# A change to a kernel

A Trainium2 kernel in Tile for eight cores. Each change is traced through the code before it is run; then its result is given, and at the end why.

## The inputs

From the reference program:

~~~python
kernel_name = 'mk_seq_preln_d1_jaxref_r8_a8c573'
_drawn_inputs = setup_float32
def setup_float32(seed: int=0):
    np.random.seed(seed)
    _w = jnp.asarray
    def _L0_attn_setup():
        import jax, jax.numpy as jnp
        import numpy as np
        B, T, E, H = (2, 256, 128, 16)
        D = E // H
        key = jax.random.key(0)
        k = jax.random.split(key, 6)
        return {'x': jax.random.normal(k[0], (B, T, E), dtype=jnp.float32), 'w_att_val': jax.random.normal(k[1], (H, D, D), dtype=jnp.float32) * (6.0 / D) ** 0.5, 'wv_w': jax.random.normal(k[2], (E, E), dtype=jnp.float32) * E ** (-0.5), 'wv_b': jnp.zeros((E,), dtype=jnp.float32), 'out_w': jax.random.normal(k[3], (E, E), dtype=jnp.float32) * E ** (-0.5), 'out_b': jnp.zeros((E,), dtype=jnp.float32)}
    _L0_attn_in = _L0_attn_setup()
    def _L0_ffn_setup():
        import jax, jax.numpy as jnp
        import numpy as np
        B, T, C, E, K, CAP, H = (8, 256, 128, 8, 2, 512, 512)
        key = jax.random.key(0)
        ks = jax.random.split(key, 6)
        s = 0.02
        return {'x': jax.random.normal(ks[0], (B, T, C), jnp.float32), 'rw1': s * jax.random.normal(ks[1], (C, H), jnp.float32), 'rb1': jnp.zeros((H,), jnp.float32), 'rw2': s * jax.random.normal(ks[2], (H, E), jnp.float32), 'rb2': jnp.zeros((E,), jnp.float32), 'ew1': s * jax.random.normal(ks[3], (E, C, H), jnp.float32), 'eb1': jnp.zeros((E, H), jnp.float32), 'ew2': s * jax.random.normal(ks[4], (E, H, C), jnp.float32), 'eb2': jnp.zeros((E, C), jnp.float32)}
    _L0_ffn_in = _L0_ffn_setup()
    _d = {'L0_attn_x': _L0_attn_in['x'], 'L0_attn_w_att_val': _L0_attn_in['w_att_val'], 'L0_attn_wv_w': _L0_attn_in['wv_w'], 'L0_attn_wv_b': _L0_attn_in['wv_b'], 'L0_attn_out_w': _L0_attn_in['out_w'], 'L0_attn_out_b': _L0_attn_in['out_b'], 'L0_ffn_rw1': _L0_ffn_in['rw1'], 'L0_ffn_rb1': _L0_ffn_in['rb1'], 'L0_ffn_rw2': _L0_ffn_in['rw2'], 'L0_ffn_rb2': _L0_ffn_in['rb2'], 'L0_ffn_ew1': _L0_ffn_in['ew1'], 'L0_ffn_eb1': _L0_ffn_in['eb1'], 'L0_ffn_ew2': _L0_ffn_in['ew2'], 'L0_ffn_eb2': _L0_ffn_in['eb2']}
    _x0 = _d['L0_attn_x']
    _d['L0_attn_x'] = jax.random.normal(jax.random.fold_in(jax.random.key(0), 1), (8, 512, 128), dtype=_x0.dtype)
    del _x0
    return _d
def setup_float32(seed=0):
    import zlib
    import numpy as np
    out = dict(_drawn_inputs(seed))
    spreads = {'L0_attn_wv_b': (0.0, 0.1),
     'L0_attn_out_b': (0.0, 0.1),
     'L0_ffn_rb1': (0.0, 0.1),
     'L0_ffn_rb2': (0.0, 0.1),
     'L0_ffn_eb1': (0.0, 0.757),
     'L0_ffn_eb2': (0.0, 0.1)}
    factors = {'L0_ffn_ew1': 2.693}
    for name, (base, spread) in spreads.items():
        noise = np.random.default_rng([zlib.crc32(name.encode()), seed]).standard_normal(out[name].shape)
        drawn = base * np.exp(spread * noise) if base else spread * noise
        out[name] = jnp.asarray(drawn.astype(out[name].dtype))
    for name, factor in factors.items():
        out[name] = (out[name] * factor).astype(out[name].dtype)
    return out
def setup_inputs():
    return {k: jnp.asarray(v).astype(jnp.bfloat16) for k, v in setup_float32(0).items()}
~~~

## The kernel

This version passes the check below.

~~~python
import numpy as np
import ml_dtypes
import concourse.bass as bass
import concourse.tile as tile
from concourse import mybir
from concourse.replica_groups import get_dma_mask_from_physical
from concourse.libnrt import CoreAddress, logical_to_physical_core_id
BF = mybir.dt.bfloat16
F32 = mybir.dt.float32
AF = mybir.ActivationFunctionType
OP = mybir.AluOpType
PSUM = bass.MemoryType.PSUM
def input_shard_spec():
    return {"L0_attn_x": (("core_a", "core_b", "hbm"), None, None)}
def kernel(tc, ins, outs):
    nc = tc.nc
    out = outs[0]
    x_d = ins["L0_attn_x"]
    NCH, NH, D, E, NE, HID = 4, 16, 8, 128, 8, 512
    cmat = np.zeros((128, 272), np.float32)
    cmat[:, 0:128] = np.eye(128)
    cmat[:, 128:256] = np.triu(np.ones((128, 128)), 1)
    cmat[:, 256:272] = np.kron(np.eye(16), np.ones((8, 1)))
    cmat_d = nc.inline_tensor(cmat.astype(ml_dtypes.bfloat16), name="cmat")
    rk = np.zeros((8, 8, 128), np.float32)
    for p in range(8):
        rk[p, :p, :] = 1.0
    rk_d = nc.inline_tensor(rk, name="rankmask")
    LIMIT = 75.0
    SCALE = 1.0 / float(np.sqrt(8.0))
    groups = [list(range(8))]
    with (
        tc.tile_pool(name="const", bufs=1) as cp,
        tc.tile_pool(name="pp", bufs=20) as pp,
        tc.tile_pool(name="hp", bufs=4) as hp,
        tc.tile_pool(name="wk", bufs=2) as wk,
        tc.tile_pool(name="sc", bufs=5, space=PSUM) as scp,
        tc.tile_pool(name="zp", bufs=1, space=PSUM) as zp,
        tc.tile_pool(name="mp", bufs=1, space=PSUM) as mp,
        tc.tile_pool(name="op", bufs=1, space=PSUM) as op_,
    ):
        xt = cp.tile([128, NCH, E], BF, name="xt")
        cm = cp.tile([128, 272], BF, name="cm")
        wbd = cp.tile([128, 4, 128], BF, name="wbd")
        wat = cp.tile([128, 8], BF, name="wat")
        wvn = cp.tile([128, 128], BF, name="wvn")
        won = cp.tile([128, 128], BF, name="won")
        wvb = cp.tile([128, 1], BF, name="wvb")
        outb = cp.tile([1, 128], BF, name="outb")
        rb2b = cp.tile([128, NE], BF, name="rb2b")
        wraw = cp.tile([128, 9, HID], BF, name="wraw")
        wlast = cp.tile([128, 9, HID], BF, name="wlast")
        w1 = cp.tile([128, 9, HID], BF, name="w1")
        w2 = cp.tile([128, NE, 4, E], BF, name="w2")
        rw2 = cp.tile([128, 4, NE], BF, name="rw2")
        b2b = cp.tile([128, NE, E], BF, name="b2b")
        rmask = cp.tile([8, 128], F32, name="rmask")
        ident, tri, blk = cm[:, 0:128], cm[:, 128:256], cm[:, 256:272]
        rw1_d, ew1_d = ins["L0_ffn_rw1"], ins["L0_ffn_ew1"]
        xpad = cp.tile([128, NCH, NH, 32], BF, name="xpad")
        nc.gpsimd.memset(wbd[:].bitcast(mybir.dt.uint32), 0)
        nc.gpsimd.memset(xpad[:].bitcast(mybir.dt.uint32), 0)
        nc.gpsimd.memset(xpad[:, :, :, 8:9], 1.0)
        nc.sync.dma_start(out=xt[:], in_=x_d.rearrange("b (p c) e -> p (b c) e", c=NCH))
        nc.scalar.dma_start(out=cm[:], in_=cmat_d[:])
        nc.scalar.dma_start(out=wvn[:], in_=ins["L0_attn_wv_w"][:, :])
        watt = ins["L0_attn_w_att_val"].rearrange("(g j) d e -> j d g e", j=4)
        for j in range(4):
            nc.sync.dma_start(out=wbd[32 * j:32 * j + 8, :, 32 * j:32 * j + 8], in_=watt[j])
        nc.sync.dma_start(out=wat[:], in_=ins["L0_attn_w_att_val"].rearrange("h d e -> (h d) e"))
        nc.sync.dma_start(out=won[:], in_=ins["L0_attn_out_w"][:, :])
        nc.sync.dma_start(out=wvb[:], in_=ins["L0_attn_wv_b"].rearrange("(p o) -> p o", o=1))
        nc.sync.dma_start(out=outb[:], in_=ins["L0_attn_out_b"].rearrange("(o e) -> o e", o=1))
        nc.sync.dma_start(out=wraw[:, 0, :], in_=rw1_d[:, :])
        nc.sync.dma_start(out=wlast[:, 0, :], in_=rw1_d[127:128, :].broadcast_to([128, HID]))
        nc.sync.dma_start(out=wraw[:, 1:9, :], in_=ew1_d.rearrange("e c h -> c e h"))
        nc.sync.dma_start(
            out=wlast[:, 1:9, :],
            in_=ew1_d[:, 127:128, :].rearrange("e c h -> c e h").broadcast_to([128, NE, HID]),
        )
        nc.sync.dma_start(out=rw2[:], in_=ins["L0_ffn_rw2"].rearrange("(j p) e -> p j e", p=128))
        nc.sync.dma_start(
            out=rb2b[:], in_=ins["L0_ffn_rb2"].rearrange("(o e) -> o e", o=1).broadcast_to([128, NE]))
        nc.sync.dma_start(out=w2[:], in_=ins["L0_ffn_ew2"].rearrange("e (j p) c -> p e j c", p=128))
        nc.sync.dma_start(
            out=b2b[:],
            in_=ins["L0_ffn_eb2"].rearrange("(o e) c -> o e c", o=1).broadcast_to([128, NE, E]),
        )
        nc.sync.dma_start(out=w1[127:128, 0, :], in_=ins["L0_ffn_rb1"].rearrange("(o h) -> o h", o=1))
        nc.sync.dma_start(out=w1[127:128, 1:9, :], in_=ins["L0_ffn_eb1"].rearrange("(o e) h -> o e h", o=1))
        pid = nc.sync.partition_id()
        nc.sync.dma_start(out=rmask[:], in_=rk_d[bass.ds(pid, 1)].rearrange("o r m -> (o r) m"))
        cnt_sb = cp.tile([1, 8], F32, name="cnt_sb")
        cnt_all = cp.tile([8, 8], F32, name="cnt_all")
        mine = [cp.tile([128, E], BF, name=f"mine{c}") for c in range(NCH)]
        fin = [cp.tile([128, 8, E], BF, name=f"fin{c}") for c in range(NCH)]
        dgs = [cp.tile([128, NE, 128], BF, name=f"dg{c}") for c in range(NCH)]
        ones_row = cp.tile([1, 128], BF, name="ones_row")
        ones_col = cp.tile([128, 1], BF, name="ones_col")
        eps = cp.tile([128, 1], F32, name="eps")
        vaug = cp.tile([128, NCH, NH, 9], BF, name="vaug")
        x2 = [cp.tile([128, 128], BF, name=f"x2_{i}") for i in range(2)]
        wz = cp.tile([128, 512], BF, name="wz")
        nc.vector.memset(wz[:], 0.0)
        nc.vector.memset(eps[:], 1e-5)
        mhalf = cp.tile([128, 1], F32, name="mhalf")
        nc.vector.memset(mhalf[:], -0.5)
        nc.vector.memset(ones_row[:], 1.0)
        nc.vector.memset(ones_col[:], 1.0)
        nc.gpsimd.memset(vaug[:, :, :, 8:9], 1.0)
        for i in range(2):
            nc.gpsimd.memset(x2[i][:, 127:128], 1.0)
        nc.scalar.preload_act_table_set("natural_log_exp_and_others")
        with tc.collective(replica_groups=groups, sems=5, shared_outs=[cnt_all[:]] + [f[:] for f in fin]) as cc, tc.manual_schedule():
            s_cnt, *s_fin = cc.sems
            st = wk.tile([128, NCH, 6], F32, name="st")
            mv = wk.tile([128, NCH, 2], F32, name="mv")
            for c in range(NCH):
                nc.vector.bn_stats(out=st[:, c, :], in_=xt[:, c, :])
            for c in range(NCH):
                nc.vector.bn_aggr(out=mv[:, c, :], in_=st[:, c, :])
            lnv = wk.tile([128, NCH], F32, name="lnv")
            rstd = wk.tile([128, NCH], F32, name="rstd")
            nc.scalar.activation(lnv[:], mv[:, :, 1], AF.Ln, bias=eps[:])
            nc.scalar.activation(rstd[:], lnv[:], AF.Exp, scale=-0.5)
            xn = cp.tile([128, NCH, E], BF, name="xn")
            for c in range(NCH):
                nc.vector.tensor_scalar(
                    out=xpad[:, c, :, 0:8], in0=xt[:, c, :].rearrange("p (h d) -> p h d", d=8),
                    scalar1=mv[:, c, 0:1], scalar2=rstd[:, c:c + 1], op0=OP.subtract, op1=OP.mult,
                )
            def norm_x(c):
                nc.vector.tensor_scalar(
                    out=xn[:, c, :], in0=xt[:, c, :], scalar1=mv[:, c, 0:1], scalar2=rstd[:, c:c + 1],
                    op0=OP.subtract, op1=OP.mult,
                )
            xg = cp.tile([128, 4, 512], BF, name="xg")
            xw = cp.tile([128, 4, 512], BF, name="xw")
            wvT = cp.tile([128, 128], BF, name="wvT")
            woT = cp.tile([128, 128], BF, name="woT")
            xT = cp.tile([128, 512], BF, name="xT")
            xres = cp.tile([128, NCH, E], F32, name="xres")
            cb = cp.tile([128, 128], F32, name="cb")
            x1 = cp.tile([128, NCH, E], F32, name="x1")
            x2T = cp.tile([128, NCH, 128], BF, name="x2T")
            yall = cp.tile([128, NCH, NE, E], BF, name="yall")
            mask = cp.tile([128, NCH, NE], BF, name="mask")
            gate = cp.tile([128, NCH, NE], F32, name="gate")
            lsa = cp.tile([128, NCH, NE], F32, name="lsa")
            mxa = cp.tile([128, NCH, NE], F32, name="mxa")
            ob = op_.tile([128, 512], F32, name="o")
            o_r = ob[:, 0:144].rearrange("p (h d) -> p h d", d=9)
            hop_a = ob[:, 144:208].bitcast(BF)
            hop_b = ob[:, 256:384]
            hop_c = ob[:, 384:392]
            def warm(n):
                t = mp.tile([128, 512], F32, name="m")
                for _ in range(n):
                    nc.tensor.matmul(t[:], lhsT=wz[:, 0:128], rhs=wz[:], start=True, stop=True)
            def group_t(g, t):
                for c in range(NCH):
                    nc.tensor.transpose(t[:, 128 * c:128 * c + 128], xpad[:, c, 4 * g:4 * g + 4, :], ident)
                nc.vector.tensor_copy(out=xg[:, g, :], in_=t)
            def xw_chunk(c, g0, g1, pool, name, act):
                t = pool.tile([128, 4, 128], F32, name=name)
                for g in range(g0, g1):
                    nc.tensor.matmul(
                        t[:, g, :], lhsT=wbd[:, g, :], rhs=xg[:, g, 128 * c:128 * c + 128], start=True, stop=True)
                gs, cs = slice(g0, g1), slice(128 * c, 128 * c + 128)
                if act:
                    nc.scalar.activation(xw[:, gs, cs], t[:, gs, :], AF.Copy)
                else:
                    nc.vector.tensor_copy(out=xw[:, gs, cs], in_=t[:, gs, :])
            pss, pts = {}, {}
            def burst(p, mid=None):
                c, g = divmod(p, 4)
                for j in range(4):
                    pss[4 * p + j] = scp.tile([128, 4, 128], F32, name="s")
                for js in ((0, 0), (1, 0), (2, 0), (0, 1), (1, 1), (2, 1), (0, 2), (1, 2), (2, 2), (3, 0),
                           (0, 3), (1, 3), (2, 3), (3, 1), (3, 2), (3, 3)):
                    j, s = js
                    if js == (3, 0) and mid:
                        mid()
                    nc.tensor.matmul(
                        pss[4 * p + j][:, s, :],
                        lhsT=xg[32 * j:32 * j + 32, g, 128 * s:128 * s + 128],
                        rhs=xw[32 * j:32 * j + 32, g, 128 * c:128 * c + 128],
                        start=True, stop=True,
                    )
            def expo(m):
                pt = pts[m] = pp.tile([128, 4, 128], BF, name="p")
                nc.scalar.activation(pt[:], pss.pop(m)[:], AF.Exp, scale=SCALE)
            def pv(m):
                h = m % 16
                pt = pts.pop(m)
                for s in range(4):
                    nc.tensor.matmul(
                        o_r[:, h, :], lhsT=pt[:, s, :], rhs=vaug[:, s, h, :], start=(s == 0), stop=(s == 3))
            wd = cp.tile([128, NH, 8], BF, name="wd")
            sq = cp.tile([128, 2, 512], BF, name="sq")
            nmax = cp.tile([16, 2], F32, name="nmax")
            ones16 = cp.tile([16, 1], F32, name="ones16")
            base = cp.tile([128, 1], F32, name="base")
            nc.gpsimd.memset(ones16[:], 1.0)
            nc.gpsimd.memset(base[:], float(np.exp(SCALE)))
            nc.gpsimd.tensor_tensor(
                out=wd[:], in0=wat[:].unsqueeze(1).broadcast_to([128, NH, 8]),
                in1=blk.unsqueeze(2).broadcast_to([128, NH, 8]), op=OP.mult)
            flag = cp.tile([1, 1], mybir.dt.int32, name="flag")
            flag_rv = []
            def check():
                nc.vector.tensor_tensor(out=sq[:, 0, :], in0=xT[:], in1=xT[:], op=OP.mult)
                t = zp.tile([128, 512], F32, name="z")
                nc.tensor.matmul(t[:], lhsT=wd[:].rearrange("p h d -> p (h d)"), rhs=xT[:], start=True, stop=True)
                nc.vector.tensor_copy(out=sq[:, 1, :], in_=t[:])
                nc.vector.tensor_tensor(out=sq[:, 1, :], in0=sq[:, 1, :], in1=sq[:, 1, :], op=OP.mult)
                yield
                for k in range(2):
                    t = (mp, zp)[k].tile([16, 512], F32, name="mz"[k])
                    nc.tensor.matmul(t[:], lhsT=blk, rhs=sq[:, k, :], start=True, stop=True)
                    nc.vector.reduce_max(out=nmax[:, k:k + 1], in_=t[:], axis=mybir.AxisListType.X)
                    yield
                over = wk.tile([16, 1], F32, name="over")
                nc.vector.tensor_scalar(
                    out=over[:], in0=nmax[:, 0:1], scalar1=nmax[:, 1:2], scalar2=(LIMIT / SCALE) ** 2,
                    op0=OP.mult, op1=OP.is_gt)
                t = mp.tile([1, 1], F32, name="m")
                nc.tensor.matmul(t[:], lhsT=over[:], rhs=ones16[:], start=True, stop=True)
                nc.vector.tensor_copy(out=flag[:], in_=t[:])
            def guard(chunks, redo, ring):
                if not flag_rv:
                    flag_rv.append(nc.values_load(flag[0:1, 0:1], engines=[
                        mybir.EngineType.PE, mybir.EngineType.DVE, mybir.EngineType.Pool]))
                with tc.If(flag_rv[0] != 0, preferred_fallthrough_block=True):
                    mxp = cp.tile([128, 4, 128], BF, name=f"mxp{chunks[0]}")
                    nc.vector.memset(mxp[:].bitcast(mybir.dt.uint32), 0)
                    n = 0
                    for c in chunks:
                        for g in range(4):
                            for j in range(4):
                                t = (mp, zp)[n % 2].tile([128, 512], F32, name="mz"[n % 2])
                                n += 1
                                nc.tensor.matmul(
                                    t[:], lhsT=xw[32 * j:32 * j + 32, g, 128 * c:128 * c + 128],
                                    rhs=xg[32 * j:32 * j + 32, g, :], start=True, stop=True)
                                nc.vector.reduce_max(
                                    out=mxp[:, g, 32 * j + 8:32 * j + 9], in_=t[:], axis=mybir.AxisListType.X)
                        t = mp.tile([128, 4, 128], BF, name="m")
                        for g in range(4):
                            nc.tensor.transpose(t[:, g, :], mxp[:, g, :], ident)
                        nc.vector.tensor_tensor(
                            out=xw[:, :, 128 * c:128 * c + 128], in0=xw[:, :, 128 * c:128 * c + 128], in1=t[:],
                            op=OP.subtract)
                    for m in ring + redo:
                        c, h = divmod(m, 16)
                        g, j = divmod(h, 4)
                        t = pss[m] if m in ring else (mp, zp)[m % 2].tile([128, 4, 128], F32, name="mz"[m % 2])
                        for s in range(4):
                            nc.tensor.matmul(
                                t[:, s, :], lhsT=xg[32 * j:32 * j + 32, g, 128 * s:128 * s + 128],
                                rhs=xw[32 * j:32 * j + 32, g, 128 * c:128 * c + 128], start=True, stop=True)
                        if m in redo:
                            sf = wk.tile([128, 512], F32, name="sf")
                            nc.vector.tensor_copy(out=sf[:], in_=t[:].rearrange("p s t -> p (s t)"))
                            nc.gpsimd.tensor_tensor(
                                out=pts[m][:].rearrange("p s t -> p (s t)"), in0=base[:].broadcast_to([128, 512]),
                                in1=sf[:], op=OP.pow)
            def post(c):
                rz = wk.tile([128, NH, 1], F32, name="rz")
                nc.vector.reciprocal(out=rz[:], in_=o_r[:, :, 8:9])
                on = wk.tile([128, NH, 8], BF, name="on")
                nc.vector.tensor_tensor(out=on[:], in0=o_r[:, :, 0:8], in1=rz[:].broadcast_to([128, NH, 8]), op=OP.mult)
                yield
                nc.tensor.transpose(hop_a, on[:].rearrange("p h d -> p (h d)"), ident)
                oT = wk.tile([128, 128], BF, name="oT")
                nc.vector.tensor_copy(out=oT[:], in_=hop_a)
                yield
                nc.tensor.matmul(hop_b, lhsT=oT[:], rhs=woT[:], start=True, stop=True)
                nc.vector.tensor_tensor(out=x1[:, c, :], in0=hop_b, in1=xres[:, c, :], op=OP.add)
                st2 = wk.tile([128, 6], F32, name="st2")
                mv2 = wk.tile([128, 2], F32, name="mv2")
                nc.vector.bn_stats(out=st2[:], in_=x1[:, c, :])
                nc.vector.bn_aggr(out=mv2[:], in_=st2[:])
                nc.vector.tensor_scalar(out=mv2[:, 1:2], in0=mv2[:, 1:2], scalar1=1e-5, scalar2=None, op0=OP.add)
                yield
                r2 = wk.tile([128, 1], F32, name="r2")
                nc.gpsimd.tensor_tensor(out=r2[:], in0=mv2[:, 1:2], in1=mhalf[:], op=OP.pow)
                xx = x2[c % 2]
                nc.vector.tensor_scalar(
                    out=xx[:, 0:127], in0=x1[:, c, 0:127], scalar1=mv2[:, 0:1], scalar2=r2[:],
                    op0=OP.subtract, op1=OP.mult,
                )
                yield
                nc.tensor.transpose(hop_a, xx[:], ident)
                nc.vector.tensor_copy(out=x2T[:, c, :], in_=hop_a)
                yield
                hr = wk.tile([128, 4, 128], BF, name="hr")
                if c < 3:
                    z = zp.tile([128, 4, 128], F32, name="z")
                    for j in range(4):
                        nc.tensor.matmul(z[:, j, :], lhsT=w1[:, 0, 128 * j:128 * j + 128], rhs=x2T[:, c, :], start=True, stop=True)
                    nc.vector.tensor_scalar(out=hr[:], in0=z[:], scalar1=0.0, scalar2=None, op0=OP.max)
                else:
                    for q in range(2):
                        z = scp.tile([128, 2, 128], F32, name="s")
                        for j in range(2):
                            jj = 2 * q + j
                            nc.tensor.matmul(z[:, j, :], lhsT=w1[:, 0, 128 * jj:128 * jj + 128], rhs=x2T[:, c, :], start=True, stop=True)
                        if q == 0:
                            nc.vector.tensor_scalar(out=hr[:, 0:2, :], in0=z[:], scalar1=0.0, scalar2=None, op0=OP.max)
                        else:
                            nc.scalar.activation(hr[:, 2:4, :], z[:], AF.Relu)
                yield
                for j in range(4):
                    nc.tensor.matmul(hop_c, lhsT=hr[:, j, :], rhs=rw2[:, j, :], start=(j == 0), stop=(j == 3))
                ls = lsa[:, c, :]
                nc.vector.tensor_tensor(out=ls, in0=hop_c, in1=rb2b[:], op=OP.add)
                mx = mxa[:, c, :]
                nc.vector.max(out=mx, in_=ls)
                nc.vector.tensor_scalar(out=mask[:, c, :], in0=ls, scalar1=mx[:, 1:2], scalar2=None, op0=OP.is_ge)
            def gates():
                df = wk.tile([128, NCH, NE], F32, name="df")
                nc.gpsimd.tensor_tensor(
                    out=df[:], in0=lsa[:], in1=mxa[:, :, 0:1].broadcast_to([128, NCH, NE]), op=OP.subtract)
                ex = wk.tile([128, NCH, NE], F32, name="ex")
                nc.scalar.activation(ex[:], df[:], AF.Exp)
                eg = wk.tile([128, NCH, NE], F32, name="eg")
                nc.gpsimd.tensor_tensor(out=eg[:], in0=ex[:], in1=mask[:], op=OP.mult)
                sm = wk.tile([128, NCH, 1], F32, name="sm")
                nc.vector.reduce_sum(out=sm[:], in_=eg[:], axis=mybir.AxisListType.X)
                rs = wk.tile([128, NCH, 1], F32, name="rs")
                nc.vector.reciprocal(out=rs[:], in_=sm[:])
                nc.gpsimd.tensor_tensor(
                    out=gate[:], in0=eg[:], in1=rs[:].broadcast_to([128, NCH, NE]), op=OP.mult)
            hhs, ys = {}, {}
            zs = {}
            yq = []
            def l1(i, pool, name, nw=0):
                c, e = divmod(i, 8)
                z = zs[i] = pool.tile([128, 4, 128], F32, name=name)
                for _ in range(nw):
                    nc.tensor.matmul(z[:, 0:3, :], lhsT=wz[:, 0:128], rhs=wz[:, 0:384], start=True, stop=True)
                for j in range(4):
                    nc.tensor.matmul(z[:, j, :], lhsT=w1[:, 1 + e, 128 * j:128 * j + 128], rhs=x2T[:, c, :], start=True, stop=True)
            def relu(i, act):
                hh = hhs[i] = hp.tile([128, 4, 128], BF, name="h")
                if act:
                    nc.scalar.activation(hh[:], zs.pop(i)[:], AF.Relu)
                else:
                    nc.vector.tensor_scalar(out=hh[:], in0=zs.pop(i)[:], scalar1=0.0, scalar2=None, op0=OP.max)
            def l2(i, pool, name):
                c, e = divmod(i, 8)
                if e % 4 == 0:
                    ys[c] = pool.tile([128, 4, E], F32, name=name)
                hh = hhs.pop(i)
                for j in range(4):
                    nc.tensor.matmul(ys[c][:, e % 4, :], lhsT=hh[:, j, :], rhs=w2[:, e, j, :], start=(j == 0), stop=(j == 3))
                if e % 4 == 3:
                    yq.append((c, e, ys[c]))
            def yevac():
                while yq:
                    c, e, y = yq.pop(0)
                    nc.vector.tensor_tensor(out=yall[:, c, e - 3:e + 1, :], in0=y[:], in1=b2b[:, e - 3:e + 1, :], op=OP.add)
            warm(8)
            twv = ob[:, 0:128].bitcast(BF)
            nc.tensor.transpose(twv[:, 0:128], wvn[:], ident)
            nc.tensor.transpose(twv[:, 128:256], won[:], ident)
            nc.vector.tensor_copy(out=wvT[:], in_=twv[:, 0:128])
            nc.vector.tensor_copy(out=woT[:], in_=twv[:, 128:256])
            group_t(0, scp.tile([128, 512], BF, name="s")[:])
            norm_x(0)
            xw_chunk(0, 0, 1, scp, "s", True)
            group_t(1, mp.tile([128, 512], BF, name="m")[:])
            burst(0)
            expo(0)
            xw_chunk(0, 1, 2, mp, "m", False)
            expo(1)
            tw = zp.tile([128, 512], F32, name="z")
            def warm_z(n):
                for _ in range(n):
                    nc.tensor.matmul(tw[:], lhsT=wz[:, 0:128], rhs=wz[:], start=True, stop=True)
            warm_z(1)
            group_t(2, mp.tile([128, 512], BF, name="m")[:])
            group_t(3, ob[:, 128:384].bitcast(BF))
            warm_z(1)
            norm_x(1)
            norm_x(2)
            norm_x(3)
            burst(1)
            xw_chunk(0, 2, 4, mp, "m", False)
            t = zp.tile([128, 512], BF, name="z")
            for c in range(NCH):
                nc.tensor.transpose(t[:, 128 * c:128 * c + 128], xn[:, c, :], ident)
            nc.vector.tensor_copy(out=xT[:], in_=t[:])
            chk = check()
            expo(2)
            tw = zp.tile([128, 512], F32, name="z")
            expo(3)
            expo(4)
            expo(5)
            burst(2)
            next(chk)
            next(chk)
            t = mp.tile([128, NCH, NH, 8], F32, name="m")
            for c in range(NCH):
                nc.tensor.matmul(t[:, c, :, :], lhsT=xT[:, 128 * c:128 * c + 128], rhs=wvT[:], start=True, stop=True)
            nc.vector.tensor_copy(out=vaug[:, :, :, 0:8], in_=t[:])
            def fold(i, eng):
                eng.tensor_tensor(
                    out=w1[0:127, i, :], in0=wraw[0:127, i, :], in1=wlast[0:127, i, :], op=OP.subtract)
            def setup_res():
                t = mp.tile([128, 128], F32, name="m")
                nc.tensor.matmul(t[:], lhsT=wvb[:].broadcast_to([128, 128]), rhs=woT[:], start=True, stop=False)
                nc.tensor.matmul(t[:], lhsT=ones_row[:], rhs=outb[:], start=False, stop=True)
                nc.vector.tensor_copy(out=cb[:], in_=t[:])
                for c in range(NCH):
                    nc.gpsimd.tensor_tensor(out=xres[:, c, :], in0=xt[:, c, :], in1=cb[:], op=OP.add)
                for i in (0, 2, 4, 6):
                    fold(i, nc.gpsimd)
                for c in range(NCH):
                    nc.gpsimd.memset(fin[c][:].bitcast(mybir.dt.uint32), 0)
            HOPS = (2, 4, 5, 10, 11, 14)
            gens = {}
            n1 = n2 = 0
            due = {}
            def hops(m, only):
                for c in list(gens):
                    d = m - 16 * (c + 1)
                    if d in HOPS and not only:
                        next(gens[c], None)
            npv = 0
            PV = {15: 6, 16: 11, 17: 16}
            for m in range(5, 64):
                j, p = m % 4, m // 4
                hops(m, True)
                if m + 1 < 64 and m != 15:
                    expo(m + 1)
                if m == 14:
                    expo(16)
                if j == 1 and 2 < p + 1 < 16:
                    burst(p + 1, (lambda: next(chk, None)) if m == 13 else None)
                while npv < PV.get(m, m if m > 17 and j in (0, 2) else 0):
                    pv(npv)
                    npv += 1
                if m in (17, 32, 48):
                    gens[m // 16 - 1] = post(m // 16 - 1)
                    next(gens[m // 16 - 1])
                hops(m, False)
                for i in due.pop(m, ()):
                    relu(i, False)
                yevac()
                if m in (15, 19, 21, 23, 25):
                    fold({15: 1, 19: 3, 21: 5, 23: 7, 25: 8}[m], nc.vector)
                if m == 15:
                    setup_res()
                if m == 9:
                    next(chk)
                if m in (11, 18, 22):
                    xw_chunk({11: 1, 18: 2, 22: 3}[m], 0, 4, zp, "z", False)
                if m == 14:
                    guard((0, 1), list(range(npv, m + 3)), list(range(m + 3, 4 * (p + 2))))
                if m == 25:
                    guard((2, 3), [], [])
                if 8 < m < 31 and j != 1 and m not in (9, 10, 11, 12, 14, 15, 16, 18, 22, 25):
                    warm(1)
                if j == 2 and n2 < n1 - 1:
                    l2(n2, mp, "m")
                    n2 += 1
                if j == 3 and m % 16 != 11 and 16 * (n1 // 8 + 1) + 15 <= m:
                    l1(n1, zp, "z", 1)
                    due.setdefault(min(63, m + 1), []).append(n1)
                    n1 += 1
            for i in due.pop(63, ()):
                relu(i, False)
            gen = post(3)
            pv(62)
            pv(63)
            next(gen)
            ybank = 0
            def start_unit(act):
                nonlocal n1
                l1(n1, scp, "s")
                relu(n1, act)
                n1 += 1
            def end_unit():
                nonlocal n2, ybank
                if n2 % 4 == 0:
                    ybank ^= 1
                l2(n2, *((zp, "z") if ybank else (mp, "m")))
                n2 += 1
            start_unit(True)
            while n2 < n1 - 1:
                end_unit()
            for n, flush in ((1, False), (3, True), (1, False), (1, False), (1, True), (0, False)):
                next(gen, None)
                for i in range(n):
                    if n1 < 24:
                        start_unit(True)
                        if i == 0 and flush:
                            yevac()
                        end_unit()
            cps = ob[0:1, 400:408]
            for c in range(NCH):
                nc.tensor.matmul(cps, lhsT=ones_col[:], rhs=mask[:, c, :], start=(c == 0), stop=(c == 3))
            nc.vector.tensor_copy(out=cnt_sb[:], in_=cps)
            gates()
            inc = cc.remote_dma_broadcast_einops(cnt_all[:], cnt_sb[:], remote_sem=s_cnt, repeat="R p c -> S (R p) c")
            cc.wait_inc(s_cnt, inc, acquire=[cnt_all[:]])
            po = ob[:, 0:32].rearrange("p (c e) -> p c e", e=8)
            for cq in range(NCH):
                nc.tensor.matmul(
                    po, lhsT=tri, rhs=mask[:, cq:cq + 1, :].broadcast_to([128, NCH, NE]), start=(cq == 0), stop=False,
                )
            for cq in range(NCH):
                for c in range(cq + 1, NCH):
                    nc.tensor.matmul(po[:, c, :], lhsT=ident, rhs=mask[:, cq, :], start=False, stop=False)
            while n2 < 32:
                if n1 < 32:
                    start_unit(n1 % 2 == 0)
                if n1 - n2 > 2 or n1 == 32:
                    end_unit()
                    yevac()
            nc.tensor.matmul(
                po, lhsT=rmask[:], rhs=cnt_all[:].unsqueeze(1).broadcast_to([8, NCH, NE]), start=False, stop=True)
            gk = wk.tile([128, NCH, NE], F32, name="gk")
            nc.vector.scalar_tensor_tensor(out=gk[:], in0=po, scalar=512.0, in1=gate[:], op0=OP.is_lt, op1=OP.mult)
            pfs = {}
            for c in range(NCH + 1):
                if c < NCH:
                    dg = dgs[c]
                    for e in range(NE):
                        if e % 8 in (2, 5, 7):
                            nc.scalar.activation(dg[:, e, :], ident, AF.Copy, scale=gk[:, c, e:e + 1])
                        else:
                            nc.vector.tensor_scalar(out=dg[:, e, :], in0=ident, scalar1=gk[:, c, e:e + 1], scalar2=None, op0=OP.mult)
                    ps = pfs[c] = scp.tile([128, E], F32, name="s")
                    for e in range(NE):
                        nc.tensor.matmul(ps[:], lhsT=dg[:, e, :], rhs=yall[:, c, e, :], start=(e == 0), stop=(e == NE - 1))
                if c:
                    nc.vector.tensor_tensor(out=mine[c - 1][:], in0=pfs[c - 1][:], in1=x1[:, c - 1, :], op=OP.add)
            for arm in tc.SwitchCoreId([mybir.EngineType.Pool], n=128):
                r = arm.logical % 8
                if r == 0:
                    total = 0
                    for q in range(1, 8):
                        sender = logical_to_physical_core_id(arm.logical + q, 0)
                        total += bin(get_dma_mask_from_physical(sender, arm.pa.phys)).count("1")
                    for c in range(NCH):
                        cc.wait_inc(s_fin[c], total, acquire=[fin[c][:]])
                else:
                    tp = logical_to_physical_core_id(arm.logical - r, 0)
                    tgt = CoreAddress.from_physical(tp)
                    for c in range(NCH):
                        cc.remote_dma(
                            fin[c][:, r, :], mine[c][:], remote_sem=s_fin[c],
                            pid=tgt.pnc, routing_id=tgt.rid,
                            dma_engine_mask=get_dma_mask_from_physical(arm.pa.phys, tp),
                        )
            ov = out.rearrange("b (p c) e -> p b c e", c=NCH)
            for c in range(NCH):
                nc.scalar.dma_start(out=ov[:, 0, c, :], in_=mine[c][:])
            for c in range(NCH):
                nc.sync.dma_start(out=ov[:, 1:8, c, :], in_=fin[c][:, 1:8, :])
~~~

## The check

Each version is built for the chip and then run in the instruction-level simulator with its race detector on. The run must end, and the outputs must be finite and agree with the reference within bounds. A version can fail by a data race, a semaphore race, a deadlock, NaN or inf, wrong values, a read of memory that it has not written, or a refusal by the build. The simulator fills memory that was never written with NaN and refuses most reads of bytes that still belong to an earlier tile. Tile gives a tile its slot at its first write; tiles of one tag take their slots in the order in which the code first writes them, while other ready work may be reordered; a deadlock over slots is found when the kernel is built.

## Change 1, to the kernel above

~~~diff
--- before.py
+++ after.py
@@ -401,10 +401,11 @@
             burst(2)
             next(chk)
             next(chk)
-            t = mp.tile([128, NCH, NH, 8], F32, name="m")
-            for c in range(NCH):
-                nc.tensor.matmul(t[:, c, :, :], lhsT=xT[:, 128 * c:128 * c + 128], rhs=wvT[:], start=True, stop=True)
-            nc.vector.tensor_copy(out=vaug[:, :, :, 0:8], in_=t[:])
+            def values():
+                t = mp.tile([128, NCH, NH, 8], F32, name="m")
+                for c in range(NCH):
+                    nc.tensor.matmul(t[:, c, :, :], lhsT=xT[:, 128 * c:128 * c + 128], rhs=wvT[:], start=True, stop=True)
+                nc.vector.tensor_copy(out=vaug[:, :, :, 0:8], in_=t[:])
             def fold(i, eng):
                 eng.tensor_tensor(
                     out=w1[0:127, i, :], in0=wraw[0:127, i, :], in1=wlast[0:127, i, :], op=OP.subtract)
@@ -439,6 +440,9 @@
                     expo(16)
                 if j == 1 and 2 < p + 1 < 16:
                     burst(p + 1, (lambda: next(chk, None)) if m == 13 else None)
+                if m == 13:
+                    values()
+                    xw_chunk(1, 0, 4, zp, "z", False)
                 while npv < PV.get(m, m if m > 17 and j in (0, 2) else 0):
                     pv(npv)
                     npv += 1
@@ -455,13 +459,13 @@
                     setup_res()
                 if m == 9:
                     next(chk)
-                if m in (11, 18, 22):
-                    xw_chunk({11: 1, 18: 2, 22: 3}[m], 0, 4, zp, "z", False)
+                if m in (18, 19):
+                    xw_chunk(m - 16, 0, 4, zp, "z", False)
                 if m == 14:
                     guard((0, 1), list(range(npv, m + 3)), list(range(m + 3, 4 * (p + 2))))
-                if m == 25:
+                if m == 21:
                     guard((2, 3), [], [])
-                if 8 < m < 31 and j != 1 and m not in (9, 10, 11, 12, 14, 15, 16, 18, 22, 25):
+                if 8 < m < 31 and j != 1 and m not in (9, 10, 11, 12, 14, 15, 16, 18, 19, 21):
                     warm(1)
                 if j == 2 and n2 < n1 - 1:
                     l2(n2, mp, "m")
~~~

### Trace

1. The diff, hunk by hunk.
   - Hunk 1 wraps the value projection in `values()`: an `mp` tile of tag "m", four matmuls from `xT` and `wvT`, and a copy into `vaug[:, :, :, 0:8]`. Nothing calls it at that place any more.
   - Hunk 2 adds, below the `burst(p + 1, ...)` line, `if m == 13:` with `values()` and `xw_chunk(1, 0, 4, zp, "z", False)`. It touches `mp`/"m", `zp`/"z", `vaug` and `xw[:, 0:4, 128:256]`.
   - Hunk 3 replaces trips 11, 18, 22 for chunks 1, 2, 3 by trips 18 and 19 for `m - 16`, that is chunks 2 and 3. Chunk 1 now comes only from hunk 2. The second guard moves from trip 25 to 21, and the `warm` exclusions lose 22 and 25 and gain 19 and 21.

2. `values()`: does any `pv` read `vaug` first?
   - The reader is `rhs=vaug[:, s, h, :]` in `pv`. The table `PV = {15: 6, 16: 11, 17: 16}` gives 0 for m from 5 to 14, so the first `pv(0)` is written at m = 15.
   - `values()` is written at m = 13, and columns 8:9 are set by the memset before the loop.
   - Its operands `xT` and `wvT` are written before the loop. Closed by the `PV` table.

3. `values()` in `mp`, a pool with `bufs=1`: do the tiles of tag "m" still follow in a workable order?
   - Generator `check()` takes z on the first `next`, m (k = 0) on the second, z (k = 1) at m = 9, and m (`over`) at m = 13 through `mid`. Then it ends, and `next(chk, None)` absorbs the end.
   - `mid` runs inside `burst(4)`, so the [1,1] tile is written, and read into `flag`, before `values()` writes its own tile.
   - The values tile is [128, 512] F32, 2 KiB, one bank. It is read by one copy straight after its four matmuls, and it is not held across another "m" tile. The next "m" users are in the guard at m = 14 and `setup_res()` at m = 15. No cycle.

4. The new `xw_chunk(1, ...)` in `zp`/"z": does something still hold that slot?
   - The last "z" tile before it is the k = 1 tile of `check()`, written at m = 9 and read by `reduce_max` in the same step. The slot is free by m = 13. Closed by that `reduce_max`.

5. Chunk 1 of `xw`: who reads it, and on which trip?
   - Inside the loop, `if j == 1 and 2 < p + 1 < 16:` calls `burst(p + 1, ...)` with `j, p = m % 4, m // 4`.
   - m = 5: p = 1, p + 1 = 2, no burst. m = 9: p + 1 = 3, `divmod(3, 4)` = (0, 3), so chunk 0, group 3.
   - m = 13: p + 1 = 4, `divmod(4, 4)` = (1, 0), so c = 1 and g = 0.
   - `burst(4)` then issues sixteen matmuls with `rhs=xw[32 * j:32 * j + 32, g, 128 * c:128 * c + 128]`, that is `xw[32j:32j+32, 0, 128:256]`.
   - In the old code the chunk came at m = 11, two trips before this read.
   - In the new code the writer is in the `if m == 13:` block, which stands after the burst statement in the same trip. The suspicion: does the burst read 128:256 with no writer in front of it?

6. The search for another earlier writer of `xw[:, 0, 128:256]`.
   - `xw_chunk(0, 0, 1, ...)`, `xw_chunk(0, 1, 2, ...)` and `xw_chunk(0, 2, 4, ...)` use `cs = slice(0, 128)`. They write columns 0:128 only.
   - `xw` is `cp.tile([128, 4, 512], BF, name="xw")` with no memset or DMA to it.
   - The guard's subtract reads and writes `xw`, but first at m = 14 and only under `tc.If`.
   - So no line writes columns 128:256 before `burst(4)`.
   - Could reordering put the chunk first? Tile takes dependencies from the order of the code: a read followed by a later write is a write-after-read edge, which holds the write behind the read. The scheduler cannot turn it round.
   - The memory belongs to `xw`, a `bufs=1` tile with its own name in the constant pool, so it holds no other tile's data. It has simply not been written, and stands as NaN.

7. Does the `mid` callback matter? It runs at `js == (3, 0)`, and it runs `next(chk, None)`, which touches `nmax`, `over`, `flag`. It writes nothing in `xw`. The suspicion of step 5 stands.

8. Does the guard at m = 14 repair the result?
   - With m = 14, p = 3, npv = 0, its lists are redo = 0..16 and ring = 17..19. These cover all four tiles of `burst(4)`, numbers 16 to 19.
   - But the recomputation is inside `with tc.If(flag_rv[0] != 0, ...)`.
   - The flag asks for a product of squared norms above `(LIMIT / SCALE) ** 2`, that is norms multiplying to more than 75 × 2.83 = 212. A normalised head of 8 values has a norm of at most about 5, and after a factor of about 2.4 from `w_att_val` the other side is about 12: near 60. The branch is not taken with these inputs.
   - In any case `expo(16)` at m = 14 precedes the guard line and consumes tile 16. No rescue.

9. What follows from the read: the matmuls put NaN in `pss[16..19]`, `expo(16)` puts NaN into `pts[16]`, `pv(16)` carries it to `o_r`, and chunk 1 of the output is lost. The first event is the read by `burst(4)` of never-written SBUF; NaN is its consequence.

10. Remaining places.
   - `xw_chunk(2)` at m = 18 and `xw_chunk(3)` at m = 19: first readers are `burst(8)` at m = 29 (c = 2) and `burst(12)` at m = 45 (c = 3). Both are later. Closed.
   - `xw_chunk(3)` at m = 19 takes "z" after the m = 18 tile was copied out. `l1` uses "z" only from m = 31, by `16 * (n1 // 8 + 1) + 15 <= m`. Closed.
   - The second guard at m = 21 needs chunks 2 and 3, written at 18 and 19, and precedes `burst(8)`. Its `xw` subtract is complete in order. Closed.
   - `warm` at m = 22 takes an "m" tile, writes it and leaves it; the next user of the tag replaces it as for the other warm trips. At m = 25, j = 1, so `j != 1` already excludes it. The bank is written by TensorE alone there. Closed.
   - Operands are unchanged in kind: Vector copies from one PSUM tile to SBUF. No legality question.

11. Weighing. The only fault found is certain on every schedule: the matmuls of `burst(4)` read `xw[32j:32j+32, 0, 128:256]` ahead of the only line that fills it. The forecast is a failure by reading memory never written, with NaN in the scores of chunk 1 as the way it might be reported instead.

Verdict before the run: it reads memory that it has not written, or goes out of bounds (chance of passing: 3 in 100).

### Result

The version read memory that it had not written, or went out of bounds.

~~~text
concourse.bass_interp.WorkerFailure: Worker process crashed during simulation: 1 (exit code 1), 2 (exit code 1), 3 (exit code 1), 4 (exit code 1), 5 (exit code 1), 6 (exit code 1), 7 (exit code 1), 8 (exit code 1)
Worker 1 raised RuntimeError: Attempt to read data for sbuf tensor xw_218 (id: 51) accessed memory that's uninitialized
(The other workers' errors are in this exception's `raised`, and on stderr.)
~~~

## Trying a fix

Step 5, confirmed by step 6: worker 1's "uninitialized" read of `xw_218` is `burst(4)` at m = 13 reading columns 128:256, with chunk 1 written only below it. The repair puts that chunk above the burst. `values()` stays, since `pv(0)` comes at m = 15.

~~~diff
--- before.py
+++ after.py
@@ -439,9 +439,10 @@
                 if m == 14:
                     expo(16)
+                if m == 13:
+                    xw_chunk(1, 0, 4, zp, "z", False)
                 if j == 1 and 2 < p + 1 < 16:
                     burst(p + 1, (lambda: next(chk, None)) if m == 13 else None)
                 if m == 13:
                     values()
-                    xw_chunk(1, 0, 4, zp, "z", False)
                 while npv < PV.get(m, m if m > 17 and j in (0, 2) else 0):
                     pv(npv)
~~~

The chunk's copy now precedes the burst, which gains a true dependency on it. The "z" slot is free after the m = 9 `reduce_max`, and the copy needs nothing from the burst, so no cycle arises. Chunks 2 and 3 precede their guard and bursts, and `vaug` is complete before m = 15. The remaining risk is a fault hidden behind the first, mainly around the guard moved to m = 21, where its lists are empty and no score tile is rewritten. Chance of passing: 92 in 100.

The patched version passed the check.

The pass confirms that writing chunk 1 above `burst(4)` cures the fault, and the only data dependency that the patch adds is that true one; the patched version was not run on a chip. Given up is the chunk's place below the burst: its matmuls and copy now come before `burst(4)`. The trip keeps m = 13, and `values()` is unmoved. The moves to m = 19 and m = 21 passed with it, not alone. The code shows no further place to mend.

## Why change 1 failed

The rule that decides: a matmul's read of never-written memory is refused by the check, and a write that stands below the read in the code cannot serve it. The earlier passing kernel was protected by chunk 1 at m = 11, between burst(3) and burst(4). Where the guard's branch at m = 14 is not taken, a chip would be harmed: by the code, those matmuls would turn whatever SBUF held into scores of heads 0 to 3 of chunk 1. That was not run.

The trace in hindsight. Steps 5 and 6 decided it, and the patched version bears them out.

Step 8 is false in "In any case" and "No rescue": `expo(16)` does come before the guard line, but `list(range(npv, m + 3))` is 0 to 16, so a taken branch rewrites `pts[16]` before pv(16). The refused read comes earlier all the same. Its head norm "at most about 5" and factor "about 2.4" are guesses, not bounds: 0.866 × sqrt(8) = 2.45 is only a root-mean-square gain, so "The branch is not taken with these inputs" is not settled by these runs.

Step 9's path of NaN to the output was not run, because the read itself stopped the simulation. Step 10 is false in "first readers are": when its branch is taken, the guard at m = 21 reads chunks 2 and 3 before `burst(8)` and `burst(12)`, though still after their writes at m = 18 and 19. The message came in the simulation, so the build had found no deadlock over slots, as steps 3, 4 and 10 have it; it left the order closings of step 10 open, and the patched version's pass agrees with them, with chunk 1 placed above the burst.

To carry over. When a producer call is moved to a later trip of an unrolled loop, compute the index its consumer uses in that trip and check that the producer is written above the consumer within the trip, not only in the same trip number.
